# A change to a kernel

A Trainium2 kernel in raw Bass. Each change is traced through the code before it is run; then its result is given, and at the end why.

## The inputs

From the reference program:

~~~python
kernel_name = 'mk_flamingo_gated_d2_seqx_r8_2c9d9b'
~~~

The reference program's inputs, by name, type and shape:

~~~text
x: float32 [2, 512, 128]
ctx_768: float32 [2, 32, 96]
g_xattn: float32 [2]
g_ffn: float32 [2]
L0_xattn_ln1_g: float32 [128]
L0_xattn_ln1_b: float32 [128]
L0_xattn_ln2_g: float32 [96]
L0_xattn_ln2_b: float32 [96]
L0_xattn_Wq: float32 [128, 128]
L0_xattn_bq: float32 [128]
L0_xattn_Wk: float32 [96, 128]
L0_xattn_bk: float32 [128]
L0_xattn_Wv: float32 [96, 128]
L0_xattn_bv: float32 [128]
L0_xattn_Wo: float32 [128, 128]
L0_xattn_bo: float32 [128]
L0_ffn_router_w: float32 [8, 128]
L0_ffn_w1: float32 [8, 128, 128]
L0_ffn_w2: float32 [8, 128, 128]
L1_xattn_Wq: float32 [128, 512]
L1_xattn_Wk: float32 [96, 512]
L1_xattn_Wv: float32 [96, 512]
L1_xattn_Wo: float32 [512, 128]
L1_xattn_bo: float32 [128]
L1_ffn_w_gate: float32 [128, 8]
L1_ffn_b_gate: float32 [8]
L1_ffn_W1: float32 [8, 128, 512]
L1_ffn_b1: float32 [8, 512]
L1_ffn_W2: float32 [8, 512, 128]
L1_ffn_b2: float32 [8, 128]
~~~

## The kernel

This version passes the check below. Parts that the changes do not touch are left out, as marked.

~~~python
import concourse.bass as bass
from concourse import mybir
from contextlib import ExitStack
P = 128
EPS = 1e-05
HALF_RANGE = 2048
ALU = mybir.AluOpType
ACT = mybir.ActivationFunctionType
AX = mybir.AxisListType
F32 = mybir.dt.float32
F16 = mybir.dt.float16
I32 = mybir.dt.int32
U32 = mybir.dt.uint32
EARLY = (("ident", 128), ("ctx", 96), ("ctxT", 64), ("gates", 4), ("vecs", 7), ("mask4", 4), ("mask2", 2),
         ("wk0", 128), ("wv0", 128), ("wq0T", 128), ("wo0", 128), ("bo0", 128), ("bo1", 128))
LATE = (("routerT", 8), ("w_gate", 8), ("b_gate", 8), ("before", 128), ("iota8", 8),
        ("before8", 64), ("thresholds", 64), ("tile_starts", 88), ("row_expert", 1))
def offsets(table):
    at, out = 0, {}
    for name, width in table:
        out[name] = (at, at + width)
        at += width
    return out, at
def gated_blocks_kernel(nc, A, out):
    B, N, D = A["x"].shape
    NC, DC = 32, 96
    K = N // P
    T = B * K
    J = B * NC
    X = 8
# ... lines 31 to 34 left out
    TS = K + X - 1
    S = TS * P
    GROUPS = ((0, 1), (1, 3), (3, 7), (7, 11))
    NG, GW = len(GROUPS), 4
    assert GROUPS[-1][1] == TS
    BR = 32 + X
    SC0, SC1 = float(D) ** -0.5, float(HD) ** -0.5
    assert S <= HALF_RANGE
    with ExitStack() as ctx:
        def sb(name, shape, dt=F32):
            return ctx.enter_context(nc.sbuf_tensor(name, shape, dt))
        bank = [ctx.enter_context(nc.psum_tensor(f"bank{i}", [P, 512], F32)) for i in range(8)]
# ... lines 47 to 50 left out
        def E(name, rows=P):
            a, b = eo[name]
            return early[0:rows, a:b]
        def Lt(name, rows=P):
            a, b = lo[name]
            return late[0:rows, a:b]
        ident = E("ident")
        x = sb("x_res", [P, T, D])
        z = sb("z", [P, T, D])
# ... lines 60 to 104 left out
        NW = 4
# ... lines 106 to 121 left out
        gt = sb("expert_gate", [P, T, X])
        zs = sb("denom", [P, T])
        oh16 = sb("chosen16", [P, T, X], F16)
        before16 = sb("before16", [P, P], F16)
# ... lines 126 to 131 left out
        pt8 = sb("pos_terms", [P, K, X])
        pos = sb("pos", [P, T])
        send = sb("slots_end", [BR, X])
        tcmp = sb("tile_over", [BR, TS, X])
        tex = sb("tile_expert", [BR, TS])
        texi = sb("tile_expert_int", [1, B * TS], I32)
        diag = sb("pos_diag", [P, T, P], F16)
        posr = sb("pos_row", [P, B * N], F16)
        iotas = sb("slot_row", [P, S], F16)
        slotc = sb("slot_col", [P, TS])
        zh = sb("z_hi", [P, T, D], F16)
        zl = sb("z_lo", [P, T, D], F16)
        G = w1[:, :, :].rearrange("p a n -> p (a n)").bitcast(F16)[:, 0:T * S].rearrange("p (k s) -> p k s", k=T)
        zsh = sb("sorted_hi", [P, 2, GW * P], F16)
        zsl = sb("sorted_lo", [P, 2, GW * P], F16)
        Q = sb("return_onehot", [P, 2, N], F16)
        yT = sb("returned_T", [P, N])
        yhl = sb("sorted_out", [P, 2, 2, D], F16)
        made = {}
        def s(name):
            if name not in made:
                made[name] = ctx.enter_context(nc.semaphore(name))
            return made[name]
        block = ctx.enter_context(nc.Block())
        def tok(a, b):
            return a[b].rearrange("(p k) d -> p k d", k=K)
        def half(t, b):
            return t[:, b * K:(b + 1) * K]
        def bc(a, shape):
            return a.unsqueeze(len(a.shape)).to_broadcast(shape)
        W0S = 4
        UW = 2 * X * P // W0S
        W1S = 2 * X
        w0f, w0hf, w0lf = (t[:, :, :].rearrange("p a n -> p (a n)") for t in (w0, w0h, w0l))
        w1f = w1[:, :, :].rearrange("p a n -> p (a n)")
        def w1_part(i, part):
            return w1s[:, i % X, i // X, part, :]
        def on_pool(g, k):
            return k in ((), (), (2, 3), range(K))[g] if g < NG else g > NG
        def slots(g):
            return GROUPS[g % NG][0] * P, GROUPS[g % NG][1] * P
        GATHER = {0: (2, 0, 2), 1: (2, 2, 4), 3: (3, 0, 2), 4: (3, 2, 4), 9: (4, 0, 4), 10: (5, 0, 4),
                  11: (6, 0, 2), 12: (6, 2, 4), 14: (7, 0, 2), 15: (7, 2, 4)}
        SORTED = {2: 2, 5: 3, 10: 4, 11: 5, 13: 6, 16: 7}
        TILES = B * TS
        def group_end(g):
            return g // NG * TS + GROUPS[g % NG][1]
        group_of = [g for g in range(B * NG) for _ in range(*GROUPS[g % NG])]
        def gather_onehot(eng, g, k):
            a, b = slots(g)
            t = g // NG * K + k
            return eng.tensor_scalar(G[:, t, a:b], iotas[:, a:b], pos[:, t:t + 1], None, ALU.is_equal)
        def onehots_made(pool_side, g, k):
            return sum(on_pool(i, j) == pool_side for i in range(g + 1) for j in range(K) if (i, j) <= (g, k))
        h0_bank, y0_bank = (bank[2], bank[3], bank[6]), (bank[4], bank[5], bank[7])
        score_bank = (bank[0], bank[6], bank[3], bank[2])
        probs_bank = (bank[1], bank[7], bank[4], bank[5])
        out_bank = (bank[0], bank[2], bank[6], bank[1])
        logit_bank = {(1, 0): bank[0], (1, 1): bank[1], (3, 0): bank[0], (3, 1): bank[1]}
        h1_bank = (bank[3], bank[6])
        turned_bank = (bank[0], bank[4])
        def y1_bank(t):
            return 2 if t >= TS and t % 2 else 7
        def gather_bank(g):
            return 5 if g % 2 and g != 3 else 4
        def rank_ps(b):
            return bank[b][:, 128:128 + (K + 1) * X]
        def out1_ps(q):
            return out_bank[q][:, 0:2 * D]
        def last_user(which, i):
            return next((j for j in range(i - 1, -1, -1) if which(j) == which(i)), None)
        W1_EARLY = 7
        ACT_MORE = (5, 7, 11)
        def gated_on_act(u):
            return u % 2 == 0 or u in ACT_MORE
        def gated_count(u):
            return sum(gated_on_act(i) == gated_on_act(u) for i in range(u + 1))
        @block.sync
        def _(sp):
            sp.dma_start(early[:, 0:eo["wk0"][0]], A["early"][:, 0:eo["wk0"][0]]).then_inc(s("early_in"), 16)
            sp.dma_start(half(x, 0), tok(A["x"], 0)).then_inc(s("x_in0"), 16)
            sp.dma_start(early[:, eo["wk0"][0]:], A["early"][:, eo["wk0"][0]:]).then_inc(s("weights0_in"), 16)
            sp.dma_start(half(x, 1), tok(A["x"], 1)).then_inc(s("x_in1"), 16)
            sp.dma_start(w0[:, :, :], A["w0"]).then_inc(s("w0_in"), 16)
            sp.dma_start(lay1[:, :, :], A["attn1"]).then_inc(s("attn1_in"), 16)
            sp.dma_start(late[:, :], A["late"]).then_inc(s("late_in"), 16)
            sp.dma_start(b12f[:, :], A["b12"]).then_inc(s("b12_in"), 16)
            for i in range(2):
                sp.dma_start(w1[:, i, :], A["w1"][:, i, :]).then_inc(s(f"w1_in{i}"), 16)
            sp.wait_ge(s("w1_lo"), W1S)
            for t in range(TILES):
                if t % TS == 0:
                    sp.wait_ge(s("tile_expert"), t // TS + 1)
                e = nc.sync.value_load(texi[0:1, t:t + 1], min_val=0, max_val=X - 1)
                if t >= NW:
                    sp.wait_ge(s("y1_ps"), t - NW + 1)
                sp.dma_start(wt[:, t % NW], w1s[:, bass.ds(e, 1)]).then_inc(s(f"weights_in{t % NW}"), 16)
                if t == TS + 5:
                    sp.wait_ge(s("x4"), 1)
                    sp.dma_start(tok(out, 0), half(x, 0)).then_inc(s("stored"), 16)
            sp.wait_ge(s("x4"), B)
            sp.dma_start(tok(out, 1), half(x, 1)).then_inc(s("stored"), 16)
            sp.wait_ge(s("stored"), 16 * B)
        @block.gpsimd
        def _(pool):
            pool.memset(nhalf[:, :], -0.5).then_inc(s("nhalf"), 1)
            pool.memset(ones_row[:, :], 1.0)
            pool.memset(ones_row32[:, :], 1.0)
            pool.memset(ones16[:, :], 1.0).then_inc(s("ones"), 1)
            pool.wait_ge(s("nhalf"), 1)
            pool.wait_ge(s("cvar"), 1)
            pool.tensor_tensor(crs[:, :], cva[:, :], nhalf[0:J, 0:1], ALU.pow).then_inc(s("crstd"), 1)
            def slot_numbers(i):
                w = S // 4
                return pool.iota(iotas[:, i * w:(i + 1) * w], [[1, w]], base=i * w, channel_multiplier=0, allow_small_or_imprecise_dtypes=True)
            def rstd(i, b):
                pool.wait_ge(s("var"), i * B + b + 1)
                pool.tensor_tensor(half(rs, b), half(va, b), half(nhalf, b), ALU.pow).then_inc(s("rstd"), 1)
            def w0_lo(i):
                pool.wait_ge(s("w0_hi"), i + 1)
                a, b = i * UW, (i + 1) * UW
                pool.tensor_tensor(w0lf[:, a:b], w0f[:, a:b], w0hf[:, a:b], ALU.subtract).then_inc(s("w0_lo"), 1)
            def w1_lo(i):
                pool.wait_ge(s("w1_hi"), i + 1)
                pool.tensor_tensor(w1_part(i, 1), w1f[:, i * F1:(i + 1) * F1], w1_part(i, 0), ALU.subtract).then_inc(s("w1_lo"), 1)
            slot_numbers(0)
            rstd(0, 0)
            slot_numbers(1)
            slot_numbers(2)
            rstd(0, 1)
            slot_numbers(3)
            pool.iota(slotc[:, :], [[P, TS]], base=0, channel_multiplier=1, allow_small_or_imprecise_dtypes=True).then_inc(s("iotas"), 1)
            for i in range(W0S):
                w0_lo(i)
            rstd(1, 0)
            for i in range(0, 6):
                w1_lo(i)
            def collect(u):
                b = u // X
                pool.wait_ge(s("y_gated_act" if gated_on_act(u) else "y_gated_dve"), gated_count(u))
                if u:
                    pool.wait_ge(s("x2"), u)
                pool.tensor_tensor(half(x, b), half(x, b), yg[:, u % 3, :].rearrange("p (k d) -> p k d", k=K), ALU.add).then_inc(s("x2"), 1)
            for u in range(2 * X):
                collect(u)
                if u == 0:
                    rstd(1, 1)
                    w1_lo(6)
                if u == X:
                    rstd(2, 0)
            w1_lo(W1_EARLY)
            rstd(2, 1)
            for i in range(W1_EARLY + 1, W1S):
                w1_lo(i)
                if i == W1_EARLY + 3:
                    rstd(3, 0)
            def z_lo(b):
                pool.wait_ge(s("z_hi"), b + 1)
                pool.tensor_tensor(half(zl, b), half(z, b), half(zh, b), ALU.subtract).then_inc(s("z_lo"), 1)
            def onehots(b):
                pool.wait_ge(s("pos"), b + 1)
                for g in range(b * NG, (b + 1) * NG):
                    for k in range(K):
                        if on_pool(g, k):
                            gather_onehot(pool, g, k).then_inc(s("onehot_pool"), 1)
# ... lines 297 to 303 left out
        def _(act):
# ... lines 305 to 307 left out
            def zT_hi(i, b):
                act.wait_ge(s("zT_ps"), i * B + b + 1)
                a.copy(zTh[:, b, :], bank[b][:, :]).then_inc(s("zT_hi"), 1)
            def w0_hi(i):
                if i == 0:
                    act.wait_ge(s("w0_in"), 16)
                a.copy(w0hf[:, i * UW:(i + 1) * UW], w0f[:, i * UW:(i + 1) * UW]).then_inc(s("w0_hi"), 1)
            def w1_hi(i):
                if i % (W1S // 2) == 0:
                    act.wait_ge(s(f"w1_in{i // (W1S // 2)}"), 16)
                a.copy(w1_part(i, 0), w1f[:, i * F1:(i + 1) * F1]).then_inc(s("w1_hi"), 1)
            def exp0(b):
                act.wait_ge(s("shift0"), b + 1)
                a.activation(pr[:, b, 0:P], sd[:, b, 0:P], ACT.Exp, scale=SC0).then_inc(s("exp0"), 1)
            def probs0_hi(b):
                act.wait_ge(s("pT0_ps"), b + 1)
                a.copy(pTh[:, b, 0:P], bank[2 + b][:, P:2 * P]).then_inc(s("pT0_hi"), 1)
            def lexp(i, b):
                act.wait_ge(s("lshift"), i * B + b + 1)
                a.activation(half(ex, b), half(ls, b), ACT.Exp).then_inc(s("lexp"), 1)
            zT_hi(0, 0)
            act.wait_ge(s("kq0_ps"), 1)
            a.copy(kq0[:, :], bank[5][:, 0:J]).then_inc(s("kq0"), 1)
            w0_hi(0)
            act.wait_ge(s("c0_ps"), 1)
            a.copy(c0h[:, :, :, :], bank[7][0:1, 256:256 + J].rearrange("p (b j) -> p b j", b=B).unsqueeze(2).to_broadcast([1, B, 4, NC])).then_inc(s("c0_hi"), 1)
            act.wait_ge(s("mask_gated"), 1)
            act.wait_ge(s("vo0_ps"), 1)
# ... lines 336 to 354 left out
            act.wait_ge(s("kq1_ps"), 1)
            a.copy(kq1h[:, :, :].rearrange("p b (h j) -> p h b j", h=H1), bank[5][:, :].rearrange("p (h b j) -> p h b j", h=H1, b=B)).then_inc(s("kq1_hi"), 1)
            w1_hi(1)
            w1_hi(2)
            w1_hi(3)
            lexp(0, 0)
            def hidden0(u):
                act.wait_ge(s("h_ps"), u + 1)
                if u >= 3:
                    act.wait_ge(s("y_ps"), u - 2)
                a.activation(hh[:, u % 3, :], h0_bank[u % 3][:, :], ACT.Relu).then_inc(s("h_hi"), 1)
            def gated(u):
                e, b = u % X, u // X
                act.wait_ge(s("y_ps"), u + 1)
                if u >= 3:
                    act.wait_ge(s("x2"), u - 2)
                act.wait_ge(s("gates_made"), b + 1)
                for k in range(K):
                    last = a.activation(yg[:, u % 3, k * D:(k + 1) * D], y0_bank[u % 3][:, k * D:(k + 1) * D], ACT.Copy, scale=gt[:, b * K + k, e:e + 1])
                last.then_inc(s("y_gated_act"), 1)
            def exp1(q):
                act.wait_ge(s("shift1"), q + 1)
                a.activation(pr[:, q % 2, :], sd[:, q % 2, :], ACT.Exp, scale=SC1).then_inc(s("exp1"), 1)
            def probs1_hi(q):
                act.wait_ge(s("pT1_ps"), q + 1)
                if q >= 2:
                    act.wait_ge(s("o1_ps"), q - 1)
                a.copy(pTh[:, q % 2, :], probs_bank[q][:, :]).then_inc(s("pT1_hi"), 1)
            def z_hi(b):
                a.copy(half(zh, b), half(z, b)).then_inc(s("z_hi"), 1)
            hidden0(0)
            w1_hi(4)
            hidden0(1)
            act.wait_ge(s("vo1_ps"), 1)
            a.activation(vo1h[:, :, :, :].rearrange("p b g d -> p (b g d)"), bank[7][:, :], ACT.Copy, scale=tg[:, 1:2]).then_inc(s("vo1_hi"), 1)
            w1_hi(5)
            for u in range(2 * X):
                if u + 2 < 2 * X:
                    hidden0(u + 2)
                if gated_on_act(u):
                    gated(u)
                if u == 3:
                    zT_hi(1, 1)
                if u == 6:
                    lexp(0, 1)
                if u in (1, 4, 5, 9):
                    w1_hi(6 + (1, 4, 5, 9).index(u))
                if u == X + 3:
                    zT_hi(2, 0)
                if u == X + 5:
                    exp1(0)
            w1_hi(10)
            probs1_hi(0)
            exp1(1)
            w1_hi(11)
            w1_hi(12)
            probs1_hi(1)
            zT_hi(2, 1)
            w1_hi(13)
            exp1(2)
            w1_hi(14)
            w1_hi(15)
            zT_hi(3, 0)
            probs1_hi(2)
            z_hi(0)
            lexp(1, 0)
            def sorted_hi(g):
                a0, b0 = slots(g)
                act.wait_ge(s("gather_ps"), g + 1)
                if g >= 2:
                    act.wait_ge(s("h1_ps"), group_end(g - 2))
                a.copy(zsh[:, g % 2, 0:b0 - a0], bank[gather_bank(g)][:, 0:b0 - a0]).then_inc(s("sorted_hi"), 1)
            def pos_row(b):
                act.wait_ge(s("pos_ps"), b + 1)
                a.copy(posr[:, b * N:(b + 1) * N], bank[b][:, :]).then_inc(s("pos_row"), 1)
            def y1_hi(t):
                act.wait_ge(s("y1_ps"), t + 1)
                if t >= 2:
                    act.wait_ge(s("returned"), t - 1)
                a.copy(yhl[:, t % 2, 0, :], bank[y1_bank(t)][:, 0:D]).then_inc(s("y1_hi"), 1)
            def returned_T(b):
                act.wait_ge(s("returned"), (b + 1) * TS)
                a.copy(yT[:, :], bank[b][:, :]).then_inc(s("yT"), 1)
            sorted_hi(0)
            sorted_hi(1)
            pos_row(0)
            for t in range(TILES):
                act.wait_ge(s("h1_ps"), t + 1)
                if t >= 2:
                    act.wait_ge(s("y1_ps"), t - 1)
                a.activation(hh[:, t % 2, :], h1_bank[t % 2][:, :], ACT.Relu).then_inc(s("h1_hi"), 1)
                if t in SORTED:
                    sorted_hi(SORTED[t])
                if t:
                    y1_hi(t - 1)
                if t == 0:
                    exp1(3)
                if t == 2:
                    probs1_hi(3)
                if t == 5:
                    zT_hi(3, 1)
                    z_hi(1)
                if t == 7:
                    lexp(1, 1)
                if t == 10:
                    pos_row(1)
                if t == TS + 1:
                    returned_T(0)
            y1_hi(TILES - 1)
            returned_T(1)
        @block.tensor
        def _(pe):
            mm, tr = nc.tensor.matmul, nc.tensor.transpose
            def mm3(out_ap, sh, sl, mh, ml, start=True, stop=True):
                mm(out_ap, sh, mh, start=start, stop=False, skip_group_check=True)
                mm(out_ap, sh, ml, start=False, stop=False, skip_group_check=True)
                return mm(out_ap, sl, mh, start=False, stop=stop, skip_group_check=True)
            pe.wait_ge(s("early_in"), 16)
            pe.wait_ge(s("cz"), 1)
            tr(bank[6][0:DC, 0:J], cz[:, :], ident[0:J, 0:J]).then_inc(s("ctx_tr"), 1)
            pe.wait_ge(s("ctx_T"), 1)
            pe.wait_ge(s("weights0_in"), 16)
            mm(bank[7][:, 0:J], E("wk0", DC), c2T[:, :], start=True, stop=True)
            mm(bank[7][:, J:2 * J], E("wv0", DC), c2T[:, :], start=True, stop=True).then_inc(s("kv0_ps"), 1)
            def transpose_z(i, b):
                pe.wait_ge(s("z"), i * B + b + 1)
                for k in range(K):
                    last = tr(bank[b][:, k * P:(k + 1) * P], z[:, b * K + k, :], ident[:, :])
                last.then_inc(s("zT_ps"), 1)
            def scores0(b):
                pe.wait_ge(s("zT_lo"), b + 1)
                pe.wait_ge(s("kq0_lo"), 1)
                for k in range(K):
                    mm3(bank[2 + b][:, k * NC:(k + 1) * NC], zTh[:, b, k * P:(k + 1) * P], zTl[:, b, k * P:(k + 1) * P],
                        kq0h[:, b * NC:(b + 1) * NC], kq0l[:, b * NC:(b + 1) * NC], start=k == 0, stop=False)
                pe.wait_ge(s("c0_lo"), 1)
                mm(bank[2 + b][:, 0:P], ones_row[:, :], c0h[0:1, b], start=False, stop=False, skip_group_check=True)
                mm(bank[2 + b][:, 0:P], ones_row[:, :], c0l[0:1, b], start=False, stop=True, skip_group_check=True).then_inc(s("s0_ps"), 1)
            transpose_z(0, 0)
            pe.wait_ge(s("kv0"), 1)
            mm(bank[5][:, 0:J], E("wq0T"), kT0[:, :], start=True, stop=True).then_inc(s("kq0_ps"), 1)
            def values0(b):
                mm(bank[6][:, b * D:(b + 1) * D], vT0[:, b], E("wo0"), start=True, stop=False, skip_group_check=True)
                return mm(bank[6][:, b * D:(b + 1) * D], ones_row32[:, :], E("bo0", 1), start=False, stop=True, skip_group_check=True)
# ... lines 499 to 508 left out
            def context1(which):
                for c in range(C1):
                    last = mm(bank[4][:, which * 256 + c * J:which * 256 + (c + 1) * J], lay1[0:DC, 1 + which, c * P:(c + 1) * P], E("ctxT", DC), start=True, stop=True)
                return last
            def turn0(b):
                pe.wait_ge(s("p0"), b + 1)
                tr(bank[2 + b][:, P:2 * P], pr[:, b, 0:P], ident[:, :]).then_inc(s("pT0_ps"), 1)
            def mix0(b):
                pe.wait_ge(s("pT0_lo"), b + 1)
                mm3(bank[b][:, :], pTh[:, b, 0:P], pTl[:, b, 0:P], vo0h[:, b], vo0l[:, b]).then_inc(s("o0_ps"), 1)
# ... lines 519 to 525 left out
            def keys1(chunks):
                for c in chunks:
                    last = mm(bank[5][:, c * P:(c + 1) * P], lay1[:, 0, c * P:(c + 1) * P], kb1[:, c], start=True, stop=True)
                return last
            keys1(range(0, 2))
            def values1(b):
                for c in range(C1):
                    r = 64 * (c % 2)
                    at = (b * 2 + c // 2) * D
                    last = mm(bank[7][r:r + 64, at:at + D], vb1[:, c, b], lay1[:, 3, c * P:(c + 1) * P], start=True, stop=c > 0, skip_group_check=True)
                    if c == 0:
                        mm(bank[7][0:NC, at:at + D], ones_row32[:, 0:NC], E("bo1", 1), start=False, stop=True, skip_group_check=True)
                return last
            def logits(i, b):
                pe.wait_ge(s("zT_lo"), i * B + b + 1)
                pe.wait_ge(s("router"), 1)
                for k in range(K):
                    at = k * X
                    last = mm3(logit_bank[i, b][:, at:at + X], zTh[:, b, k * P:(k + 1) * P], zTl[:, b, k * P:(k + 1) * P],
                               rth[:, i // 2 * X:(i // 2 + 1) * X], rtl[:, i // 2 * X:(i // 2 + 1) * X])
                last.then_inc(s("lg_ps"), 1)
# ... lines 547 to 552 left out
            def up0(u):
                e, b = u % X, u // X
                if u >= 3:
                    pe.wait_ge(s("h_lo"), u - 2)
                mm3(h0_bank[u % 3][:, :], w0h[:, 0, e * P:(e + 1) * P], w0l[:, 0, e * P:(e + 1) * P], zTh[:, b, :], zTl[:, b, :]).then_inc(s("h_ps"), 1)
            def y_taken(u):
                pe.wait_ge(s("y_gated_act" if gated_on_act(u) else "y_gated_dve"), gated_count(u))
# ... lines 560 to 572 left out
            def scores1(q):
                b = q // 2
                if q == 3:
                    pe.wait_ge(s("x3"), 2)
                pe.wait_ge(s("zT_lo"), 2 * B + b + 1)
                for v in range(2):
                    k = (q % 2) * 2 + v
                    last = mm3(score_bank[q][:, v * 256:(v + 1) * 256], zTh[:, b, k * P:(k + 1) * P], zTl[:, b, k * P:(k + 1) * P], kq1h[:, b], kq1l[:, b])
                last.then_inc(s("s1_ps"), 1)
            def turn1(q):
                pe.wait_ge(s("p1"), q + 1)
                if q == 1:
                    pe.wait_ge(s("pT1_lo"), 1)
                for v in range(4):
                    last = tr(probs_bank[q][:, v * P:(v + 1) * P], pr[:, q % 2, v * P:(v + 1) * P], ident[:, :])
                last.then_inc(s("pT1_ps"), 1)
            def mix1(q):
                b = q // 2
                pe.wait_ge(s("pT1_lo"), q + 1)
                for v in range(2):
                    for g in range(2):
                        c = (v * 2 + g) * P
                        last = mm3(out1_ps(q)[:, v * D:(v + 1) * D], pTh[:, q % 2, c:c + P], pTl[:, q % 2, c:c + P],
                                   vo1h[:, b, g, :], vo1l[:, b, g, :], start=g == 0, stop=g == 1)
                last.then_inc(s("o1_ps"), 1)
# ... lines 598 to 627 left out
            def ranks(b):
                pe.wait_ge(s("chosen"), b + 1)
                mm(rank_ps(b)[:, 0:K * X], before16[:, :], half(oh16, b), start=True, stop=True, skip_group_check=True)
                for k in range(K):
                    last = mm(rank_ps(b)[:, (k + 1) * X:].rearrange("p (t e) -> p t e", e=X), ones16[:, :],
                              oh16[:, b * K + k, :].unsqueeze(1).to_broadcast([P, K - k, X]), start=False, stop=True, skip_group_check=True)
                last.then_inc(s("rank_ps"), 1)
            def pos_rows(b):
                pe.wait_ge(s("diag"), b + 1)
                for k in range(K):
                    last = mm(bank[b][:, k * P:(k + 1) * P], ones16[:, :], diag[:, b * K + k, :], start=True, stop=True)
                last.then_inc(s("pos_ps"), 1)
            def gather(g, k0, k1):
                a0, b0 = slots(g)
                w = b0 - a0
                pe.wait_ge(s("z_lo"), g // NG + 1)
                if last_user(gather_bank, g) is not None and k0 == 0:
                    pe.wait_ge(s("sorted_lo"), last_user(gather_bank, g) + 1)
                for k in range(k0, k1):
                    if on_pool(g, k):
                        pe.wait_ge(s("onehot_pool"), onehots_made(True, g, k))
                    else:
                        pe.wait_ge(s("onehot"), onehots_made(False, g, k))
                    t = g // NG * K + k
                    mm(bank[gather_bank(g)][:, 0:w], zh[:, t, :], G[:, t, a0:b0], start=k == 0, stop=False)
                    last = mm(bank[gather_bank(g)][:, 0:w], zl[:, t, :], G[:, t, a0:b0], start=False, stop=k == K - 1)
                if k1 == K:
                    last.then_inc(s("gather_ps"), 1)
            def up1(t):
                g = group_of[t]
                o = (t % TS - GROUPS[g % NG][0]) * P
                if t % TS == 0:
                    pe.wait_ge(s("tile_select"), t // TS + 1)
                if t == 1:
                    pe.wait_ge(s("x3"), 3)
                pe.wait_ge(s(f"weights_in{t % NW}"), 16 * (t // NW + 1))
                if t % TS == GROUPS[g % NG][0]:
                    pe.wait_ge(s("sorted_lo"), g + 1)
                for c in range(M1):
                    wh, wl = (wt[:, t % NW, 0, part, c * P:(c + 1) * P] for part in range(2))
                    mm3(h1_bank[t % 2][:, c * P:(c + 1) * P], wh, wl, zsh[:, g % 2, o:o + P], zsl[:, g % 2, o:o + P], stop=False)
                    last = mm(h1_bank[t % 2][:, c * P:(c + 1) * P], b12s[:, c * P:(c + 1) * P], sel[:, t // TS, t % TS:t % TS + 1].to_broadcast([BR, P]),
                              start=False, stop=True, skip_group_check=True)
                last.then_inc(s("h1_ps"), 1)
            def down1(t):
                pe.wait_ge(s("h1_lo"), t + 1)
                if last_user(y1_bank, t) is not None:
                    pe.wait_ge(s("y1_lo"), last_user(y1_bank, t) + 1)
                for c in range(M1):
                    wh, wl = (wt[:, t % NW, 1, part, c * P:(c + 1) * P] for part in range(2))
                    hc, lc = (h[:, t % 2, c * P:(c + 1) * P] for h in (hh, hl))
                    mm(bank[y1_bank(t)][:, 0:D], hc, wh, start=c == 0, stop=False, skip_group_check=True)
                    mm(bank[y1_bank(t)][:, 0:D], lc, wh, start=False, stop=False, skip_group_check=True)
                    mm(bank[y1_bank(t)][:, 0:D], hc, wl, start=False, stop=False, skip_group_check=True)
                mm(bank[y1_bank(t)][:, 0:D], sel[:, t // TS, t % TS:t % TS + 1].to_broadcast([BR, P]), b12s[:, F1:F1 + D],
                   start=False, stop=True, skip_group_check=True).then_inc(s("y1_ps"), 1)
            def give_back(t):
                b = t // TS
                if t % TS == 0:
                    pe.wait_ge(s("pos_row"), b + 1)
                pe.wait_ge(s("y1_lo"), t + 1)
                for part in range(2):
                    last = mm(bank[b][:, :], yhl[:, t % 2, part, :], Q[:, t % 2, :], start=t % TS == 0 and part == 0, stop=t % TS == TS - 1 and part == 1,
                              skip_group_check=True)
                last.then_inc(s("returned"), 1)
            def turn_back(b):
                pe.wait_ge(s("yT"), b + 1)
                for k in range(K):
                    last = tr(turned_bank[b][:, k * D:(k + 1) * D], yT[:, k * P:(k + 1) * P], ident[:, :])
                last.then_inc(s("turned"), 1)
            mix1(2)
            ranks(0)
            gather(0, 0, K)
            gather(1, 0, K)
            pos_rows(0)
            up1(0)
            for t in range(TILES):
                if t + 1 < TILES:
                    up1(t + 1)
                if t in GATHER:
                    gather(*GATHER[t])
                down1(t)
                if t:
                    give_back(t - 1)
                if t == 0:
                    turn1(3)
                if t == 2:
                    mix1(3)
                if t == 4:
                    transpose_z(3, 1)
                if t == 5:
                    logits(3, 1)
                if t == 6:
                    ranks(1)
                if t == 9:
                    pos_rows(1)
                if t == TS + 1:
                    turn_back(0)
            give_back(TILES - 1)
            turn_back(1)
        @block.vector
        def _(dve):
            v = nc.vector
            step = [0]
            def link(ins):
                step[0] += 1
                ins.then_inc(s("dve_step"), 1)
                dve.wait_ge(s("dve_step"), step[0])
            def stats(i, b):
                for k in range(K):
                    last = v.bn_stats(st[:, b * K + k, :], x[:, b * K + k, :])
                link(last)
                for k in range(K):
                    last = v.bn_aggr(mv[:, b * K + k, :], st[:, b * K + k, :])
                link(last)
                if i == 0:
                    v.tensor_scalar(half(va, b), mv[:, b * K:(b + 1) * K, 1], 1.0 + EPS, EPS * EPS, ALU.mult, ALU.add).then_inc(s("var"), 1)
                else:
                    v.tensor_scalar(half(va, b), mv[:, b * K:(b + 1) * K, 1], EPS, None, ALU.add).then_inc(s("var"), 1)
            def apply(i, b):
                dve.wait_ge(s("rstd"), i * B + b + 1)
                for k in range(K):
                    t = b * K + k
                    last = v.tensor_scalar(z[:, t, :], x[:, t, :], mv[:, t, 0:1], rs[:, t:t + 1], ALU.subtract, ALU.mult)
                last.then_inc(s("z"), 1)
            def zT_lo(i, b):
                dve.wait_ge(s("zT_hi"), i * B + b + 1)
                v.tensor_tensor(zTl[:, b, :], bank[b][:, :], zTh[:, b, :], ALU.subtract).then_inc(s("zT_lo"), 1)
            def split(hi, lo, src):
                link(v.tensor_copy(hi, src))
                return v.tensor_tensor(lo, src, hi, ALU.subtract)
            dve.wait_ge(s("early_in"), 16)
            link(v.bn_stats(cst[:, :], E("ctx", J)))
            link(v.bn_aggr(cmv[:, :], cst[:, :]))
            v.tensor_scalar(cva[:, :], cmv[:, 1:2], EPS, None, ALU.add).then_inc(s("cvar"), 1)
            dve.wait_ge(s("crstd"), 1)
            v.tensor_scalar(cz[:, :], E("ctx", J), cmv[:, 0:1], crs[:, 0:1], ALU.subtract, ALU.mult).then_inc(s("cz"), 1)
            dve.wait_ge(s("x_in0"), 16)
            stats(0, 0)
            vec = E("vecs")
            dve.wait_ge(s("ctx_tr"), 1)
            v.tensor_scalar(c2T[:, :], bank[6][0:DC, 0:J], vec[0:DC, 5:6], vec[0:DC, 6:7], ALU.mult, ALU.add).then_inc(s("ctx_T"), 1)
            dve.wait_ge(s("tanh"), 1)
            v.tensor_scalar(mask4g[:, :], E("mask4"), tg[:, 0:1], None, ALU.mult).then_inc(s("mask_gated"), 1)
            apply(0, 0)
            dve.wait_ge(s("kv0_ps"), 1)
            v.tensor_scalar(kT0[:, :], bank[7][:, 0:J], vec[:, 3:4], None, ALU.add)
            v.tensor_scalar(vT0[:, :, :, :], bank[7][:, J:2 * J].rearrange("p (b j) -> p b j", b=B).unsqueeze(2).to_broadcast([P, B, 4, NC]),
                            vec[:, 4:5], None, ALU.add).then_inc(s("kv0"), 1)
            dve.wait_ge(s("x_in1"), 16)
            stats(0, 1)
            dve.wait_ge(s("kq0_ps"), 1)
            dve.wait_ge(s("kq0"), 1)
            link(v.tensor_scalar(kq0h[:, :], bank[5][:, 0:J], vec[:, 0:1], None, ALU.mult))
            v.scalar_tensor_tensor(kq0l[:, :], bank[5][:, 0:J], vec[:, 0:1], kq0h[:, :], ALU.mult, ALU.subtract).then_inc(s("kq0_lo"), 1)
            zT_lo(0, 0)
            dve.wait_ge(s("c0_hi"), 1)
# ... lines 785 to 787 left out
            def softmax_shift(Sc, q, Gr, w, shift):
                sq = sd[:, q, 0:Gr * w].rearrange("p (g w) -> p g w", g=Gr)
                link(v.tensor_reduce(mx[:, q, 0:Gr], Sc, AX.X, ALU.max))
                v.tensor_tensor(sq, Sc, bc(mx[:, q, 0:Gr], [P, Gr, w]), ALU.subtract).then_inc(s(shift), 1)
            def softmax_divide(q, Gr, w, expd, made, count):
                pq = pr[:, q, 0:Gr * w].rearrange("p (g w) -> p g w", g=Gr)
                dve.wait_ge(s(expd), count)
                link(v.tensor_reduce(sm[:, q, 0:Gr], pq, AX.X, ALU.add))
                link(v.reciprocal(ri[:, q, 0:Gr], sm[:, q, 0:Gr]))
                v.tensor_tensor(pq, pq, bc(ri[:, q, 0:Gr], [P, Gr, w]), ALU.mult).then_inc(s(made), 1)
            def shift0(b):
                dve.wait_ge(s("s0_ps"), b + 1)
                softmax_shift(bank[2 + b][:, 0:P].rearrange("p (k j) -> p k j", k=K), b, K, NC, "shift0")
            def probs0_lo(b):
                dve.wait_ge(s("pT0_hi"), b + 1)
                v.tensor_tensor(pTl[:, b, 0:P], bank[2 + b][:, P:2 * P], pTh[:, b, 0:P], ALU.subtract).then_inc(s("pT0_lo"), 1)
            def first_out(b):
                dve.wait_ge(s("o0_ps"), b + 1)
                link(v.tensor_tensor(half(x, b), bank[b][:, :].rearrange("p (k d) -> p k d", k=K), half(x, b), ALU.add))
            shift0(0)
            softmax_divide(0, K, NC, "exp0", "p0", 1)
            dve.wait_ge(s("vo0_hi"), 1)
            for k in range(K):
                last = v.scalar_tensor_tensor(vo0l[:, :, k, :], bank[6][:, 0:B * D].rearrange("p (b d) -> p b d", b=B), mask4g[:, k:k + 1],
                                              vo0h[:, :, k, :], ALU.mult, ALU.subtract)
            last.then_inc(s("vo0_lo"), 1)
            probs0_lo(0)
# ... lines 815 to 817 left out
            v.tensor_copy(before16[:, :], Lt("before"))
            v.tensor_copy(ident16[:, :], ident)
            first_out(0)
            stats(1, 0)
# ... lines 822 to 829 left out
            def gate(i, b):
# ... lines 831 to 833 left out
                if i == 0:
                    link(v.tensor_copy(half(lg, b), ps))
                else:
                    link(v.tensor_tensor(half(lg, b), ps, Lt("b_gate").unsqueeze(1).to_broadcast(full), ALU.add))
                for k in range(K):
                    last = v.max(m8[:, b * K + k, :], lg[:, b * K + k, :])
                link(last)
                def shift():
                    v.tensor_tensor(half(ls, b), half(lg, b), bc(m8[:, b * K:(b + 1) * K, 0], full), ALU.subtract).then_inc(s("lshift"), 1)
                if i == 0:
                    shift()
# ... lines 845 to 848 left out
                if i == 1:
                    v.tensor_tensor(half(oh16, b), which, bc(i8[:, b * K:(b + 1) * K, 0], full), ALU.is_equal).then_inc(s("chosen"), 1)
                    shift()
                v.tensor_tensor(half(oh, b), which, bc(i8[:, b * K:(b + 1) * K, 0], full), ALU.is_equal)
                if i == 0:
                    link(v.tensor_tensor(half(oh2, b), which, bc(i8[:, b * K:(b + 1) * K, 1], full), ALU.is_equal))
                    link(v.tensor_tensor(half(oh, b), half(oh, b), half(oh2, b), ALU.add))
            def gate_values(i, b):
                full = [P, K, X]
                dve.wait_ge(s("lexp"), i * B + b + 1)
                link(v.tensor_reduce(half(zs, b), half(ex, b), AX.X, ALU.add))
                link(v.reciprocal(half(zs, b), half(zs, b)))
                link(v.tensor_scalar(half(zs, b), half(zs, b), tg[:, 2 + i:3 + i], None, ALU.mult))
                if i == 0:
                    link(v.tensor_tensor(half(gt, b), half(ex, b), half(oh, b), ALU.mult))
                    v.tensor_tensor(half(gt, b), half(gt, b), bc(half(zs, b), full), ALU.mult).then_inc(s("gates_made"), 1)
            gate(0, 0)
            def lo0(u):
                dve.wait_ge(s("h_hi"), u + 1)
                v.scalar_tensor_tensor(hl[:, u % 3, :], h0_bank[u % 3][:, :], 0.0, hh[:, u % 3, :], ALU.max, ALU.subtract).then_inc(s("h_lo"), 1)
            def gated(u):
                e, b = u % X, u // X
                dve.wait_ge(s("y_ps"), u + 1)
                dve.wait_ge(s("gates_made"), b + 1)
                if u >= 3:
                    dve.wait_ge(s("x2"), u - 2)
                v.tensor_tensor(yg[:, u % 3, :].rearrange("p (k d) -> p k d", k=K), y0_bank[u % 3][:, :].rearrange("p (k d) -> p k d", k=K),
                                bc(gt[:, b * K:(b + 1) * K, e], [P, K, D]), ALU.mult).then_inc(s("y_gated_dve"), 1)
            def shift1(q):
                dve.wait_ge(s("s1_ps"), q + 1)
                if q >= 2:
                    dve.wait_ge(s("exp1"), q - 1)
                softmax_shift(score_bank[q][:, :].rearrange("p (g j) -> p g j", j=NC), q % 2, 16, NC, "shift1")
            def divide1(q):
                softmax_divide(q % 2, 16, NC, "exp1", "p1", q + 1)
            def probs1_lo(q):
                dve.wait_ge(s("pT1_hi"), q + 1)
                v.tensor_tensor(pTl[:, q % 2, :], probs_bank[q][:, :], pTh[:, q % 2, :], ALU.subtract).then_inc(s("pT1_lo"), 1)
            def out1(q):
                dve.wait_ge(s("o1_ps"), q + 1)
                v.tensor_tensor(x[:, 2 * q:2 * q + 2, :], out1_ps(q).rearrange("p (u d) -> p u d", u=2),
                                x[:, 2 * q:2 * q + 2, :], ALU.add).then_inc(s("x3"), 1)
            lo0(0)
            dve.wait_ge(s("kq1_hi"), 1)
# ... lines 893 to 897 left out
            v.scalar_tensor_tensor(vo1l[:, :, :, :].rearrange("p b g d -> p (b g d)"), bank[7][:, :], tg[:, 1:2],
                                   vo1h[:, :, :, :].rearrange("p b g d -> p (b g d)"), ALU.mult, ALU.subtract).then_inc(s("vo1_lo"), 1)
            for u in range(2 * X):
                if u + 2 < 2 * X:
# ... lines 902 to 924 left out
            divide1(0)
            shift1(1)
            probs1_lo(0)
            dve.wait_ge(s("x2"), 2 * X)
            stats(2, 1)
            divide1(1)
            apply(2, 1)
            out1(0)
            probs1_lo(1)
            zT_lo(2, 1)
            out1(1)
            dve.wait_ge(s("x3"), 2)
            stats(3, 0)
            shift1(2)
            apply(3, 0)
            divide1(2)
            zT_lo(3, 0)
            probs1_lo(2)
            gate(1, 0)
            def bases(b):
                dve.wait_ge(s("rank_ps"), b + 1)
                rank = rank_ps(b).rearrange("p (t e) -> p t e", e=X)
                link(v.tensor_tensor(cmp[:, :, :], bc(rank[:, K, :], [P, X, 8]), Lt("thresholds").rearrange("p (e j) -> p e j", e=X), ALU.is_gt))
                link(v.tensor_reduce(ntile[:, b], cmp[:, :, :], AX.X, ALU.add))
                link(v.tensor_tensor(bas8[:, :, :], ntile[:, b].unsqueeze(1).to_broadcast([P, X, X]), Lt("before8").rearrange("p (e j) -> p e j", e=X), ALU.mult))
                link(v.tensor_reduce(base[:, b], bas8[:, :, :], AX.X, ALU.add))
            def positions(b):
                rank = rank_ps(b).rearrange("p (t e) -> p t e", e=X)
                v.tensor_tensor(pt8[:, :, :], rank[:, 0:K, :], base[:, b].unsqueeze(1).to_broadcast([P, K, X]), ALU.add)
                link(v.scalar_tensor_tensor(send[:, :], ntile[0:BR, b], float(P), base[0:BR, b], ALU.mult, ALU.add))
                v.tensor_tensor(pt8[:, :, :], pt8[:, :, :], half(oh, b), ALU.mult)
                link(v.tensor_tensor(tcmp[:, :, :], send[:, :].unsqueeze(1).to_broadcast([BR, TS, X]), Lt("tile_starts", BR).rearrange("p (t e) -> p t e", t=TS), ALU.is_le))
                v.tensor_reduce(tex[:, :], tcmp[:, :, :], AX.X, ALU.add).then_inc(s("tile_counts"), 1)
                v.tensor_reduce(half(pos, b), pt8[:, :, :], AX.X, ALU.add).then_inc(s("pos"), 1)
                dve.wait_ge(s("tile_counts"), b + 1)
                v.tensor_scalar(texi[:, b * TS:(b + 1) * TS], tex[0:1, :], float(X - 1), None, ALU.min).then_inc(s("tile_expert"), 1)
                v.tensor_scalar(sel[:, b], tex[:, :], Lt("row_expert", BR), None, ALU.is_equal).then_inc(s("tile_select"), 1)
                dve.wait_ge(s("pos"), b + 1)
            def onehots(g):
                for k in range(K):
                    if not on_pool(g, k):
                        gather_onehot(v, g, k).then_inc(s("onehot"), 1)
            def pos_diag(b):
                for k in range(K):
                    last = v.tensor_scalar(diag[:, b * K + k, :], ident16[:, :], pos[:, b * K + k:b * K + k + 1], None, ALU.mult)
                last.then_inc(s("diag"), 1)
            def sorted_lo(g):
                a0, b0 = slots(g)
                dve.wait_ge(s("sorted_hi"), g + 1)
                v.tensor_tensor(zsl[:, g % 2, 0:b0 - a0], bank[gather_bank(g)][:, 0:b0 - a0], zsh[:, g % 2, 0:b0 - a0], ALU.subtract).then_inc(s("sorted_lo"), 1)
            def return_onehot(t):
                b = t // TS
                if t >= 2:
                    dve.wait_ge(s("returned"), t - 1)
                v.tensor_scalar(Q[:, t % 2, :], posr[:, b * N:(b + 1) * N], slotc[:, t % TS:t % TS + 1], None, ALU.is_equal).then_inc(s("return_onehot"), 1)
            def y1_lo(t):
                dve.wait_ge(s("y1_hi"), t + 1)
                v.tensor_tensor(yhl[:, t % 2, 1, :], bank[y1_bank(t)][:, 0:D], yhl[:, t % 2, 0, :], ALU.subtract).then_inc(s("y1_lo"), 1)
            def last_out(b):
                dve.wait_ge(s("turned"), b + 1)
                for t in range(b * K, (b + 1) * K):
                    last = v.scalar_tensor_tensor(x[:, t, :], turned_bank[b][:, t % K * D:(t % K + 1) * D], zs[:, t:t + 1], x[:, t, :], ALU.mult, ALU.add)
                last.then_inc(s("x4"), 1)
            bases(0)
            positions(0)
            dve.wait_ge(s("iotas"), 1)
            dve.wait_ge(s("w1_lo"), W1S)
            onehots(0)
            onehots(1)
            pos_diag(0)
            sorted_lo(0)
            out1(2)
            shift1(3)
            sorted_lo(1)
            onehots(2)
            dve.wait_ge(s("pos_row"), 1)
            for t in range(TILES):
                dve.wait_ge(s("h1_hi"), t + 1)
                v.scalar_tensor_tensor(hl[:, t % 2, :], h1_bank[t % 2][:, :], 0.0, hh[:, t % 2, :], ALU.max, ALU.subtract).then_inc(s("h1_lo"), 1)
                if t in SORTED:
                    sorted_lo(SORTED[t])
                if t:
                    y1_lo(t - 1)
                return_onehot(t)
                if t == 0:
                    divide1(3)
                if t == 2:
                    probs1_lo(3)
                if t == 3:
                    out1(3)
                    dve.wait_ge(s("x3"), T // 2)
                    stats(3, 1)
                if t == 4:
                    apply(3, 1)
                if t == 5:
                    zT_lo(3, 1)
                if t == 6:
                    gate(1, 1)
                if t == 7:
                    bases(1)
                if t == 8:
                    positions(1)
                if t == 9:
                    onehots(4)
                    pos_diag(1)
                if t == 11:
                    gate_values(1, 0)
                    gate_values(1, 1)
                if t == TS - 1:
                    dve.wait_ge(s("pos_row"), 2)
                if t == TS + 2:
                    last_out(0)
            y1_lo(TILES - 1)
            last_out(1)
_OUT = ((2, 512, 128), "float32")
def kernel(**inputs):
    import numpy as np
    import concourse.bacc as bacc
    from concourse import mybir
    from concourse.bass_utils import run_bass_kernel_spmd
    a = {k: np.asarray(v) for k, v in inputs.items()}
    X = a["L1_ffn_w_gate"].shape[1]
    M = a["L1_ffn_W1"].shape[2] // P
    J, DC = a["ctx_768"].shape[0] * a["ctx_768"].shape[1], a["ctx_768"].shape[2]
    TS = a["x"].shape[1] // P + X - 1
    def table(columns, parts):
        at, width = offsets(columns)
        out = np.zeros((P, width), np.float32)
        for name, part in parts.items():
            lo, hi = at[name]
            part = np.asarray(part)
            out[0:part.shape[0], lo:hi] = part.reshape(part.shape[0], hi - lo)
        return out
    def rows(v, n=P):
        return np.broadcast_to(v.reshape(1, -1), (n, v.size))
# ... lines 1060 to 1065 left out
    sent = {
        "x": a["x"],
        "early": table(EARLY, {
            "ident": np.eye(P, dtype=np.float32), "ctx": ctx, "ctxT": ctx.T,
            "gates": rows(np.concatenate([a["g_xattn"], a["g_ffn"]])), "vecs": vecs,
            "mask4": p[:, None] // 32 == np.arange(4), "mask2": p[:, None] // 64 == np.arange(2),
# ... lines 1072 to 1096 left out
    for name, value in sent.items():
        value = np.ascontiguousarray(value)
        arrays[f"in_{name}_dram"] = value
        args[name] = nc.dram_tensor(f"in_{name}_dram", value.shape, mybir.dt.from_np(value.dtype), kind="ExternalInput").ap()
    out = nc.dram_tensor("out_0_dram", _OUT[0], mybir.dt.from_np(np.dtype(_OUT[1])), kind="ExternalOutput").ap()
# ... lines 1102 to 1105 left out
~~~

## The check

Each version is built for the chip and then run in the instruction-level simulator with its race detector on. The run must end, and the outputs must be finite and agree with the reference within bounds. A version can fail by a data race, a semaphore race, a deadlock, NaN or inf, wrong values, a read of memory that it has not written, or a refusal by the build. The simulator fills memory that was never written with NaN and refuses most reads of bytes that still belong to an earlier tile.

## Change 1, to the kernel above

~~~diff
--- before.py
+++ after.py
@@ -189,7 +189,7 @@
         out_bank = (bank[0], bank[2], bank[6], bank[1])
         logit_bank = {(1, 0): bank[0], (1, 1): bank[1], (3, 0): bank[0], (3, 1): bank[1]}
         h1_bank = (bank[3], bank[6])
-        turned_bank = (bank[0], bank[4])
+        turned_bank = ((bank[0], bank[5]), (bank[4], bank[5]))
         def y1_bank(t):
             return 2 if t >= TS and t % 2 else 7
         def gather_bank(g):
@@ -227,11 +227,13 @@
                     sp.wait_ge(s("y1_ps"), t - NW + 1)
                 sp.dma_start(wt[:, t % NW], w1s[:, bass.ds(e, 1)]).then_inc(s(f"weights_in{t % NW}"), 16)
                 if t == TS + 5:
-                    sp.wait_ge(s("x4"), 1)
+                    sp.wait_ge(s("x4"), 2)
                     sp.dma_start(tok(out, 0), half(x, 0)).then_inc(s("stored"), 16)
-            sp.wait_ge(s("x4"), B)
-            sp.dma_start(tok(out, 1), half(x, 1)).then_inc(s("stored"), 16)
-            sp.wait_ge(s("stored"), 16 * B)
+            for h in range(2):
+                k = h * K // 2
+                sp.wait_ge(s("x4"), 2 + h + 1)
+                sp.dma_start(tok(out, 1)[:, k:k + K // 2], x[:, K + k:K + k + K // 2]).then_inc(s("stored"), 16)
+            sp.wait_ge(s("stored"), 16 * (1 + 2))
         @block.gpsimd
         def _(pool):
             pool.memset(nhalf[:, :], -0.5).then_inc(s("nhalf"), 1)
@@ -434,7 +436,8 @@
                 a.copy(yhl[:, t % 2, 0, :], bank[y1_bank(t)][:, 0:D]).then_inc(s("y1_hi"), 1)
             def returned_T(b):
                 act.wait_ge(s("returned"), (b + 1) * TS)
-                a.copy(yT[:, :], bank[b][:, :]).then_inc(s("yT"), 1)
+                for h in range(2):
+                    a.copy(yT[:, h * N // 2:(h + 1) * N // 2], bank[b][:, h * N // 2:(h + 1) * N // 2]).then_inc(s("yT"), 1)
             sorted_hi(0)
             sorted_hi(1)
             pos_row(0)
@@ -691,10 +694,11 @@
                               skip_group_check=True)
                 last.then_inc(s("returned"), 1)
             def turn_back(b):
-                pe.wait_ge(s("yT"), b + 1)
-                for k in range(K):
-                    last = tr(turned_bank[b][:, k * D:(k + 1) * D], yT[:, k * P:(k + 1) * P], ident[:, :])
-                last.then_inc(s("turned"), 1)
+                for h in range(2):
+                    pe.wait_ge(s("yT"), b * 2 + h + 1)
+                    for k in range(h * K // 2, (h + 1) * K // 2):
+                        last = tr(turned_bank[b][h][:, k * D:(k + 1) * D], yT[:, k * P:(k + 1) * P], ident[:, :])
+                    last.then_inc(s("turned"), 1)
             mix1(2)
             ranks(0)
             gather(0, 0, K)
@@ -981,10 +985,12 @@
                 dve.wait_ge(s("y1_hi"), t + 1)
                 v.tensor_tensor(yhl[:, t % 2, 1, :], bank[y1_bank(t)][:, 0:D], yhl[:, t % 2, 0, :], ALU.subtract).then_inc(s("y1_lo"), 1)
             def last_out(b):
-                dve.wait_ge(s("turned"), b + 1)
-                for t in range(b * K, (b + 1) * K):
-                    last = v.scalar_tensor_tensor(x[:, t, :], turned_bank[b][:, t % K * D:(t % K + 1) * D], zs[:, t:t + 1], x[:, t, :], ALU.mult, ALU.add)
-                last.then_inc(s("x4"), 1)
+                for h in range(2):
+                    dve.wait_ge(s("turned"), b * 2 + h + 1)
+                    for k in range(h * K // 2, (h + 1) * K // 2):
+                        t = b * K + k
+                        last = v.scalar_tensor_tensor(x[:, t, :], turned_bank[b][h][:, k * D:(k + 1) * D], zs[:, t:t + 1], x[:, t, :], ALU.mult, ALU.add)
+                    last.then_inc(s("x4"), 1)
             bases(0)
             positions(0)
             dve.wait_ge(s("iotas"), 1)
~~~

### Trace

1. The diff, hunk by hunk.
 - `turned_bank` becomes a pair of banks per batch: (bank 0, bank 5) for b=0 and (bank 4, bank 5) for b=1.
 - SP: the wait before the first store is `x4` >= 2. The batch 1 store is cut into two, after `x4` >= 3 and >= 4. The end waits for `stored` >= 48.
 - ACT `returned_T`: two copies of 256 columns from `bank[b]` to `yT`, each incrementing `yT`.
 - PE `turn_back`: per half, a wait on `yT`, two transposes into `turned_bank[b][h]`, and an increment of `turned`.
 - DVE `last_out`: per half, a wait on `turned`, two updates of `x`, and an increment of `x4`.

2. Constants. B=2, N=512, D=128, so K=4, T=8, X=8, TS=4+8-1=11 and TILES=22. The groups per batch are (0,1), (1,3), (3,7), (7,11), with NG=4.

3. Do the semaphore counts close? `yT`: the copies for b=0 give 1 and 2, and those for b=1 give 3 and 4. PE waits for `b * 2 + h + 1` = 1, 2, 3, 4. `turned` and `x4` follow the same series. SP waits for `x4` >= 2 at t=16, which is both halves of batch 0, then 3 and 4. Each counter is raised by one engine only. `stored` gets 3 x 16 = 48 and is waited for only in full, so shared increments from several DMAs do no harm. The counts close.

4. Are the slices right? `h * K // 2` is 0 then 2, and `(h + 1) * K // 2` is 2 then 4. `h * N // 2` is 0 then 256. The store takes `tok(out, 1)[:, 0:2]` from `x[:, 4:6]`, then `[:, 2:4]` from `x[:, 6:8]`, so shapes agree. The transposes of half h read `yT` columns 256h to 256h+255, exactly what copy h wrote. They land in columns 256h on of their bank, where `last_out` reads `k * D`. The values are right if nothing disturbs the banks.

5. Could the SP wait close a cycle? SP issues the weights of tile 16, then waits for `x4` >= 2. `last_out(0)` runs at DVE t=13 and needs `turned` >= 2 from PE t=12, which needs weights only up to tile 13. Those were issued earlier. No cycle.

6. `returned_T(0)` and `turn_back(0)` on bank 0. ACT now runs two copies:
 `a.copy(yT[:, h * N // 2:(h + 1) * N // 2], bank[b][:, h * N // 2:(h + 1) * N // 2]).then_inc(s("yT"), 1)`.
 With b=0 the second reads bank 0, columns 256 to 511, on all 128 partitions. PE waits for `yT` >= 1 only, then transposes into `turned_bank[0][0]` = bank 0, columns 0 to 255, on all partitions. Is there an order between the second ACT copy and these two transposes? The wait for `yT` >= 2 is met only in the second trip of PE's loop, after the transposes of h=0 are issued. Previously one copy of the whole bank came before the only increment, so `yT` >= 1 closed this pair.

7. Does some other wait on PE cover that second copy? PE t=12 issues `up1(13)`, `gather(6, 2, 4)`, `down1(12)`, `give_back(11)`, `turn_back(0)`. `down1(12)` needs `h1_lo` >= 13, so `h1_hi(12)` on ACT, which precedes `returned_T(0)`. `give_back(11)` needs `y1_lo` >= 12, so `y1_hi(11)`, also before it in ACT's t=12 trip. Nothing from after `returned_T(0)` is waited for. The accesses touch disjoint columns of one bank in the same quadrants. The Trainium skill's PSUM page says the hardware does not arbitrate here: a TensorE write and a ScalarE read of one bank and quadrant at once raise a collision error even at different addresses. This pair is unordered.

8. Can the two meet in time? ACT's second copy follows the first directly, and the first copy's completion is what releases PE. If PE is already waiting, its transposes start while the second copy reads. If PE arrives late, after `y1_lo(11)` and `give_back(11)`, the copy may have finished, but no semaphore says so. The conflict depends on the schedule here, though it is not ordered in any.

9. Bank 5 before `turn_back(0)`: who used it last? `gather_bank(5)` is 5, filled at PE t=10 by `GATHER[10] = (5, 0, 4)`. Its readers are `sorted_hi(5)` and `sorted_lo(5)`. `up1(12)`, issued in PE trip 11, is the first tile of group 5 and waits for `sorted_lo` >= 6. The readers are done before trip 12, so this side holds.

10. Bank 5 after `turn_back(0)`: `gather_bank(7)` is also 5, and `GATHER[14] = (7, 0, 2)` writes 512 columns of it, with `start=k == 0`. The reader to protect is `last_out(0)` half 1 on DVE, bank 5 columns 256 to 511, at DVE t=13 after `h1_lo(13)`, `sorted_lo(6)`, `y1_lo(12)` and `return_onehot(13)`.
 PE's waits up to `gather(7, 0, 2)`: `up1(14)` waits for `sorted_lo` >= 7; `down1(13)` for `h1_lo` >= 14; `give_back(12)` for `y1_lo` >= 13; `up1(15)` starts no group and waits only for its weights. The gather waits for `sorted_lo` >= `last_user` + 1 = 6, `z_lo` >= 2 and `onehot_pool`, all met earlier. Every DVE increment in this list comes before `last_out(0)` in DVE order. The first later one is `h1_lo` >= 15 in `down1(14)`, issued after the gather.

11. Do the weights order it indirectly? SP waits for `x4` only after issuing tile 16's weights, while `up1(15)` needs tile 15's. They do not. So the gather's write of bank 5 is unordered with DVE's read of the same bytes: a second race, this time a true overlap of addresses. The old code kept batch 0's result in bank 0, which no gather uses.

12. The end, batch 1. `returned_T(1)` reads bank 1 while PE writes bank 4, then bank 5, so step 6 has no twin. `sorted_lo(7)` read bank 5, and `up1(18)` waited for `sorted_lo` >= 8. Bank 4's last gather is g=6, whose `sorted_lo` >= 7 was waited for by `up1(14)`. `yT` is rewritten only after `returned` >= 22, which lies behind the transposes of `turn_back(0)` in PE order. SP's first batch 1 store reads `x[:, 4:6]` while DVE updates `x[:, 6:8]`; the bytes are disjoint. All of these close.

13. Weighing. Two pairs stand open: ACT's second read of bank 0 against PE's first transposes in `turn_back(0)`, met first, at t=12; and DVE's read of bank 5 against `gather(7, 0, 2)` at t=14. Neither has an ordering wait on any printed line. Counts and shapes agree and no cycle exists, so a detector of unordered accesses should be what stops this version, with a PSUM data race.

Verdict before the run: it fails with a data race (chance of passing: 4 in 100).

### Result

The version failed with a data race.

~~~text
PsumBankConflict: PSUM bank conflict (core 0): PE WRITE(bank0) and the earlier Activation READ(bank0) both use PSUM bank 0, partitions 0-31, and nothing orders them: the earlier instruction is Activation instruction #154 and engine PE is only synchronized with Activation instructions through #153.
Prior Instruction I-895 : ACT TensorCopy out=[dt.float32@returned_T_set+256:[[512, 128], [1, 256]]] in=[dt.float32@bank0_set+256:[[512, 128], [1, 256]]]  update:S[yT]++1
Current Instruction I-2138 :  PE Matmult wait:S[yT]>=1 out=[dt.float32@bank0_set:[[512, 128], [1, 128]]] in=[dt.float32@early_set:[[1073, 128], [1, 128]], dt.float32@returned_T_set:[[512, 128], [1, 128]]] start_tensor_calc=True stop_tensor_calc=True is_transpose=True tile_size=(128, 128) tile_position=(0, 0) 
~~~

## Trying a fix

Step 6 found it: Activation #154 is the second copy, bank0 columns 256 to 511; PE's `yT` >= 1 covers only #153. Batch 0's first half needs another bank: swap the pair. Step 11's bank 5 race needs `gather(7, 0, 2)` off bank 5, as g=3 already is.

~~~diff
--- before.py
+++ after.py
@@ -190,9 +190,9 @@
         logit_bank = {(1, 0): bank[0], (1, 1): bank[1], (3, 0): bank[0], (3, 1): bank[1]}
         h1_bank = (bank[3], bank[6])
-        turned_bank = ((bank[0], bank[5]), (bank[4], bank[5]))
+        turned_bank = ((bank[5], bank[0]), (bank[4], bank[5]))
         def y1_bank(t):
             return 2 if t >= TS and t % 2 else 7
         def gather_bank(g):
-            return 5 if g % 2 and g != 3 else 4
+            return 5 if g % 2 and g % NG != 3 else 4
         def rank_ps(b):
             return bank[b][:, 128:128 + (K + 1) * X]
~~~

The first transposes now write bank 5, free since `up1(12)`; bank 0 is written only after `yT` >= 2, behind both copies. Gather 7 in bank 4 follows `sorted_lo` >= 7, which `up1(14)` already awaits, so no cycle appears. In batch 1, `up1(18)` frees bank 4, and `y1_lo` >= 22 puts bank 5's old reads first. Counts stay unchanged. The remaining risk is an unprinted user of bank 4 or a refusal of the split store. Chance of passing: 91 in 100.

The patched version passed the check.

The run confirms that the patched version passes with both hunks; neither was tested alone, so the need for the gather hunk rests on the printed waits, and the patched version was not run on a chip. The patch cures the fault and adds no wait; one awaited count does change, as `gather(7, 0, 2)` now waits for `sorted_lo` >= 7 instead of 6. It keeps the split in halves for both batches and gives up only separate banks for gathers 6 and 7. The printed code shows no further place to mend.

## Why change 1 failed

The deciding rule stands in the message and on the Trainium skill's PSUM page: two engines' uses of one bank and quadrant need an order, even at disjoint columns. Before the change, a single whole-bank copy preceded batch 0's only `yT` increment. On a chip an overlap raises `PSUM_COLLISION`, and a colliding reader mostly gets wrong data; whether these two overlap in time there is not run.

The trace in hindsight. The forecast was right. Step 6 decided it, and step 7 ruled out cover from other waits; the message confirms both. The second fault, in steps 10 and 11, follows from the printed waits, but the failing run stopped before it, so it is not run. One detail of step 10 is wrong: `onehot_pool` is not met earlier, since `gather(6, 2, 4)` waits only up to 14 and `gather(7, 0, 2)` is the first to wait for 15 and 16. On the printed lines Pool makes those one-hots after `pos` >= 2, which DVE raises at t=8, so that wait does not order the gather after `last_out(0)`; Pool's lines 297 to 303 are left out. The patched version avoids it by keeping `gather(7, 0, 2)` out of bank 5. Step 12's finding that batch 1 is clean agrees with the pass, which keeps that split, although group 7 is now gathered in bank 4.

To carry over. When one PSUM copy is split so that TensorE can start after its first part, check whether TensorE's output lies in a bank and quadrant that the later parts still read; disjoint columns do not help. When the output is moved to another bank, check the next matmul that writes there against the readers of the output.
